# Splitting the last expert unit, its down projection, the final residual add and the output store into two token halves

A Trainium2 kernel in raw Bass, reviewed for correctness before it was run.

## The reference

~~~python
import numpy as np
import jax
import jax.numpy as jnp
def _softmax(x, axis=-1):
    return jax.nn.softmax(x, axis=axis)
def _gelu(x):
    return jax.nn.gelu(x, approximate=True)
def _silu(x):
    return jax.nn.silu(x)
def _sigmoid(x):
    return jax.nn.sigmoid(x)
def _layernorm(x, axis=-1, eps=1e-05):
    m = jnp.mean(x, axis=axis, keepdims=True)
    v = jnp.var(x, axis=axis, keepdims=True)
    return (x - m) / jnp.sqrt(v + eps)
def _scatter_add(tgt, idx, src, axis=0):
    return tgt.at[idx].add(src)
def _segment_sum(src, seg, n):
    return jax.ops.segment_sum(src, seg, n)
kernel_name = 'mk_xattn_ffn_d1_seqx_r8_74af0e'
def setup_inputs(seed: int=0):
    np.random.seed(seed)
    _w = jnp.asarray
    def _rec_inputs():
        import jax
        import jax.numpy as jnp
        _rk = jax.random.key(seed)
        x = -0.000125 + 0.9999 * jax.random.normal(jax.random.fold_in(_rk, 1), (4, 512, 128), jnp.float32)
        _lenS = 512 - jax.random.randint(jax.random.fold_in(_rk, 7), (4,), 0, max(1, 512 // 4) + 1, jnp.int32)
        _lenS2 = 77 - jax.random.randint(jax.random.fold_in(_rk, 8), (4,), 0, max(1, 77 // 4) + 1, jnp.int32)
        _ctx_768P = jax.random.normal(jax.random.fold_in(_rk, 11), (4, 16, 96), jnp.float32)
        _ctx_768c = jax.random.dirichlet(jax.random.fold_in(_rk, 511), 0.3 * jnp.ones((16,), jnp.float32), (4, 77))
        _ctx_768t = jnp.einsum('bsk,bkd->bsd', _ctx_768c, _ctx_768P)
        _ctx_768t = _ctx_768t * jax.lax.rsqrt(jnp.mean(jnp.square(_ctx_768t)) + 1e-12) * 0.953939
        ctx_768 = 0.00272024 + 0.999456 * (_ctx_768t + 0.3 * jax.random.normal(jax.random.fold_in(_rk, 611), (4, 77, 96), jnp.float32))
        return (x, ctx_768)
    x, ctx_768 = _rec_inputs()
    def _L0_xattn_setup():
        import jax, jax.numpy as jnp
        import numpy as np
        N_HEADS = 16
        DIM_EMBED = 128
        DIM_CROSS = 96
        DIM_HEAD = DIM_EMBED // N_HEADS
        key = jax.random.key(seed)
        ks = jax.random.split(key, 10)
        B, Sq, Sk = (8, 512, 77)
        s_e = 1.0 / np.sqrt(DIM_EMBED)
        s_c = 1.0 / np.sqrt(DIM_CROSS)
        return {'x': jax.random.normal(ks[0], (B, Sq, DIM_EMBED), jnp.float32), 'y': jax.random.normal(ks[1], (B, Sk, DIM_CROSS), jnp.float32), 'wq': jax.random.normal(ks[2], (DIM_EMBED, DIM_EMBED), jnp.float32) * s_e, 'bq': jax.random.normal(ks[3], (DIM_EMBED,), jnp.float32) * 0.01, 'wk': jax.random.normal(ks[4], (DIM_CROSS, DIM_EMBED), jnp.float32) * s_c, 'bk': jax.random.normal(ks[5], (DIM_EMBED,), jnp.float32) * 0.01, 'wv': jax.random.normal(ks[6], (DIM_CROSS, DIM_EMBED), jnp.float32) * s_c, 'bv': jax.random.normal(ks[7], (DIM_EMBED,), jnp.float32) * 0.01, 'wo': jax.random.normal(ks[8], (DIM_EMBED, DIM_EMBED), jnp.float32) * s_e, 'bo': jax.random.normal(ks[9], (DIM_EMBED,), jnp.float32) * 0.01}
    _L0_xattn_all = _L0_xattn_setup()
    _L0_xattn_in = {k: v for k, v in _L0_xattn_all.items() if k in ('wq', 'bq', 'wk', 'bk', 'wv', 'bv', 'wo', 'bo')}
    del _L0_xattn_all
    def _L0_ffn_setup():
        import jax, jax.numpy as jnp
        import numpy as np
        DIM = 128
        EXPERT_DIM = 64
        N_EXPERTS = 16
        TOPK = 2
        SHARED_HIDDEN = EXPERT_DIM * TOPK
        B, T = (4, 128)
        def _moe_forward(x, router_w, router_bias, up_proj, gate_proj, down_proj, sh_gate, sh_up, sh_down):
            Bb, Tt, D = x.shape
            flat = x.reshape(Bb * Tt, D)
            N = flat.shape[0]
            logits = flat @ router_w.T
            topk_scores, topk_idx = jax.lax.top_k(logits + router_bias, TOPK)
            topk_scores = jax.nn.softmax(topk_scores, axis=-1)
            combine = jnp.zeros((N, N_EXPERTS), flat.dtype)
            combine = combine.at[jnp.arange(N)[:, None], topk_idx].add(topk_scores)
            up_all = jnp.einsum('nd,kde->nke', flat, up_proj)
            gate_all = jnp.einsum('nd,kde->nke', flat, gate_proj)
            hidden = jax.nn.silu(gate_all) * up_all
            down_all = jnp.einsum('nke,ked->nkd', hidden, down_proj)
            out = jnp.einsum('nk,nkd->nd', combine, down_all)
            sh_hidden = jax.nn.silu(flat @ sh_gate.T) * (flat @ sh_up.T)
            out = out + sh_hidden @ sh_down.T
            return out.reshape(Bb, Tt, D)
        key = jax.random.key(seed)
        ks = jax.random.split(key, 9)
        std = 0.02
        return {'x': jax.random.normal(ks[0], (B, T, DIM), jnp.float32), 'router_w': jax.random.normal(ks[1], (N_EXPERTS, DIM), jnp.float32) * std, 'router_bias': jnp.zeros((N_EXPERTS,), jnp.float32), 'up_proj': jax.random.normal(ks[2], (N_EXPERTS, DIM, EXPERT_DIM), jnp.float32) * std, 'gate_proj': jax.random.normal(ks[3], (N_EXPERTS, DIM, EXPERT_DIM), jnp.float32) * std, 'down_proj': jax.random.normal(ks[4], (N_EXPERTS, EXPERT_DIM, DIM), jnp.float32) * std, 'sh_gate': jax.random.normal(ks[5], (SHARED_HIDDEN, DIM), jnp.float32) * std, 'sh_up': jax.random.normal(ks[6], (SHARED_HIDDEN, DIM), jnp.float32) * std, 'sh_down': jax.random.normal(ks[7], (DIM, SHARED_HIDDEN), jnp.float32) * std}
    _L0_ffn_all = _L0_ffn_setup()
    _L0_ffn_in = {k: v for k, v in _L0_ffn_all.items() if k in ('router_w', 'router_bias', 'up_proj', 'gate_proj', 'down_proj', 'sh_gate', 'sh_up', 'sh_down')}
    del _L0_ffn_all
    return {'x': x, 'ctx_768': ctx_768, 'L0_xattn_wq': _L0_xattn_in['wq'], 'L0_xattn_bq': _L0_xattn_in['bq'], 'L0_xattn_wk': _L0_xattn_in['wk'], 'L0_xattn_bk': _L0_xattn_in['bk'], 'L0_xattn_wv': _L0_xattn_in['wv'], 'L0_xattn_bv': _L0_xattn_in['bv'], 'L0_xattn_wo': _L0_xattn_in['wo'], 'L0_xattn_bo': _L0_xattn_in['bo'], 'L0_ffn_router_w': _L0_ffn_in['router_w'], 'L0_ffn_router_bias': _L0_ffn_in['router_bias'], 'L0_ffn_up_proj': _L0_ffn_in['up_proj'], 'L0_ffn_gate_proj': _L0_ffn_in['gate_proj'], 'L0_ffn_down_proj': _L0_ffn_in['down_proj'], 'L0_ffn_sh_gate': _L0_ffn_in['sh_gate'], 'L0_ffn_sh_up': _L0_ffn_in['sh_up'], 'L0_ffn_sh_down': _L0_ffn_in['sh_down']}
def reference(x, ctx_768, L0_xattn_wq, L0_xattn_bq, L0_xattn_wk, L0_xattn_bk, L0_xattn_wv, L0_xattn_bv, L0_xattn_wo, L0_xattn_bo, L0_ffn_router_w, L0_ffn_router_bias, L0_ffn_up_proj, L0_ffn_gate_proj, L0_ffn_down_proj, L0_ffn_sh_gate, L0_ffn_sh_up, L0_ffn_sh_down):
    import jax
    import jax.numpy as jnp
    def _L0_xattn_ref(x, y, wq, bq, wk, bk, wv, bv, wo, bo):
        import jax, jax.numpy as jnp
        import numpy as np
        N_HEADS = 16
        DIM_EMBED = 128
        DIM_CROSS = 96
        DIM_HEAD = DIM_EMBED // N_HEADS
        B, Sq, E = x.shape
        H, D = (N_HEADS, DIM_HEAD)
        q = (x @ wq + bq).reshape(B, Sq, H, D).transpose(0, 2, 1, 3)
        k = (y @ wk + bk).reshape(B, -1, H, D).transpose(0, 2, 1, 3)
        v = (y @ wv + bv).reshape(B, -1, H, D).transpose(0, 2, 1, 3)
        scores = jnp.einsum('bhqd,bhkd->bhqk', q, k) / jnp.sqrt(jnp.asarray(D, x.dtype))
        attn = jax.nn.softmax(scores, axis=-1)
        out = jnp.einsum('bhqk,bhkd->bhqd', attn, v)
        out = out.transpose(0, 2, 1, 3).reshape(B, Sq, E)
        return out @ wo + bo
    def _L0_ffn_ref(x, router_w, router_bias, up_proj, gate_proj, down_proj, sh_gate, sh_up, sh_down):
        import jax, jax.numpy as jnp
        import numpy as np
        DIM = 128
        EXPERT_DIM = 64
        N_EXPERTS = 16
        TOPK = 2
        SHARED_HIDDEN = EXPERT_DIM * TOPK
        B, T = (4, 128)
        def _moe_forward(x, router_w, router_bias, up_proj, gate_proj, down_proj, sh_gate, sh_up, sh_down):
            Bb, Tt, D = x.shape
            flat = x.reshape(Bb * Tt, D)
            N = flat.shape[0]
            logits = flat @ router_w.T
            topk_scores, topk_idx = jax.lax.top_k(logits + router_bias, TOPK)
            topk_scores = jax.nn.softmax(topk_scores, axis=-1)
            combine = jnp.zeros((N, N_EXPERTS), flat.dtype)
            combine = combine.at[jnp.arange(N)[:, None], topk_idx].add(topk_scores)
            up_all = jnp.einsum('nd,kde->nke', flat, up_proj)
            gate_all = jnp.einsum('nd,kde->nke', flat, gate_proj)
            hidden = jax.nn.silu(gate_all) * up_all
            down_all = jnp.einsum('nke,ked->nkd', hidden, down_proj)
            out = jnp.einsum('nk,nkd->nd', combine, down_all)
            sh_hidden = jax.nn.silu(flat @ sh_gate.T) * (flat @ sh_up.T)
            out = out + sh_hidden @ sh_down.T
            return out.reshape(Bb, Tt, D)
        return _moe_forward(x, router_w, router_bias, up_proj, gate_proj, down_proj, sh_gate, sh_up, sh_down)
    x = x + _L0_xattn_ref(_layernorm(x, axis=-1), ctx_768, L0_xattn_wq, L0_xattn_bq, L0_xattn_wk, L0_xattn_bk, L0_xattn_wv, L0_xattn_bv, L0_xattn_wo, L0_xattn_bo)
    x = x + _L0_ffn_ref(_layernorm(x, axis=-1), L0_ffn_router_w, L0_ffn_router_bias, L0_ffn_up_proj, L0_ffn_gate_proj, L0_ffn_down_proj, L0_ffn_sh_gate, L0_ffn_sh_up, L0_ffn_sh_down)
    return x
_drawn_inputs = setup_inputs
def setup_inputs(seed=0):
    import zlib
    import numpy as np
    out = dict(_drawn_inputs(seed))
    spreads = {'L0_ffn_router_bias': (0.0, 0.8)}
    factors = {'L0_xattn_bq': 8.0,
     'L0_xattn_bk': 8.0,
     'L0_xattn_bv': 6.443,
     'L0_xattn_bo': 5.852,
     'L0_ffn_router_w': 8.0,
     'L0_ffn_up_proj': 8.0,
     'L0_ffn_gate_proj': 8.0,
     'L0_ffn_down_proj': 8.0,
     'L0_ffn_sh_gate': 8.0,
     'L0_ffn_sh_up': 8.0,
     'L0_ffn_sh_down': 8.0}
    for name, (base, spread) in spreads.items():
        noise = np.random.default_rng([zlib.crc32(name.encode()), seed]).standard_normal(out[name].shape)
        drawn = base * np.exp(spread * noise) if base else spread * noise
        out[name] = jnp.asarray(drawn.astype(out[name].dtype))
    for name, factor in factors.items():
        out[name] = (out[name] * factor).astype(out[name].dtype)
    return out
~~~

## The kernel before

This version passed the check below.

Parts that the change does not touch are left out, as marked.

~~~python
from contextlib import ExitStack
import concourse.bass as bass
from concourse import mybir
F32 = mybir.dt.float32
F32R = mybir.dt.float32r
U32 = mybir.dt.uint32
ALU = mybir.AluOpType
ACT = mybir.ActivationFunctionType
AX = mybir.AxisListType
P = 128
QUAD = 32
EPS = 1e-5
def build(nc, x, ctx_t, wq, bq, wk, wv, wo, bo, router_t, router_bias, up, gate, down,
          sh_gate_t, sh_up_t, sh_down_t, consts, v_mask_c, out):
    B, S, D = x.shape
    H, HD = 16, D // 16
    G, HG = 4, 4
    SK = ctx_t.shape[2]
    C1 = ctx_t.shape[0]
    GK = HG * SK
    KC = [(0, 104), (104, 206), (206, 308)]
    NJ = len(KC)
    T = S // P
    E, _, F = up.shape
    NP = E // 2
    NU = NP + 1
    SCALE = float(HD) ** -0.5
    assert D == P and GK == KC[-1][1] and 2 * F == P and HG * HD == QUAD
    ctx = ExitStack()
    with ctx:
        def sb(name, shape, dt=F32):
            return ctx.enter_context(nc.sbuf_tensor(name, shape, dt))
        def sem(name):
            return ctx.enter_context(nc.semaphore(name))
        x_sb = sb("x_sb", [P, B, T, D])
        x_bo = sb("x_bo", [P, B, T, D])
        x2 = sb("x2", [P, B, T, D])
        ctx_sb = sb("ctx_sb", [C1, B, SK])
        ctx_rep = sb("ctx_rep", [C1, B, HG, SK])
# ... lines 40 to 55 left out
        rb_sb = sb("rb_sb", [P, E])
        wg_sb = sb("wg_sb", [P, NU, P])
        wu_sb = sb("wu_sb", [P, NU, P])
        wg_hi = sb("wg_hi", [P, NU, P], F32R)
        wg_lo = sb("wg_lo", [P, NU, P], F32R)
        wu_hi = sb("wu_hi", [P, NU, P], F32R)
        wu_lo = sb("wu_lo", [P, NU, P], F32R)
        wd_sb = sb("wd_sb", [P, NU, D])
        sel = sb("sel", [P, E, F], F32R)
        k_st = sb("k_st", [P, G, B * SK], F32R)
# ... lines 66 to 97 left out
        comb_t = sb("comb_t", [P, B * S], F32R)
        silu = sb("silu", [P, 2, S])
        hid_u = sb("hid_u", [P, 2, S])
        hid = sb("hid", [P, 3, S])
        y_sb = sb("y_sb", [P, 2, T, D])
        banks = [ctx.enter_context(nc.psum_tensor(f"bank{i}", [P, 512], F32)) for i in range(8)]
        po, pd = banks[6], banks[7]
        acc = pd
        names = ("consts", "v_mask", "ctx", "wk", "wv", "wq", "bq", "wo", "bo", "rw", "rb", "wgu", "wd")
        ld = {n: sem(f"ld_{n}") for n in names}
        ld_x = [sem(f"ld_x{b}") for b in range(B)]
        bank_ready = [sem(f"bank{k}_ready") for k in range(6)]
        dve_step = sem("dve_step")
        var_ready = [sem("var1_ready"), sem("var2_ready")]
# ... lines 112 to 149 left out
        silu_done = sem("silu_done")
        hid_u_done = sem("hid_u_done")
        hid_ready = sem("hid_ready")
        down_done = sem("down_done")
        y_ready = sem("y_ready")
        out_done = [sem("out_done_even"), sem("out_done_odd")]
        def projections(b):
            return [("norm", b, 0), ("xt", b, 0)] + [("q", b, g) for g in range(G)]
        def maxima(b):
            return [("sq", b, m) for m in range(T * G)]
        def place_maxima(b):
            return [("place_max", b, 0), ("max", b, 0)]
        def attention(b):
            steps = []
            for m in range(NJ * G):
                steps.append(("st", b, m))
                if m in (6, 10):
                    steps.append(("weigh", b, (m - 6) // G))
            return steps + [("weigh", b, NJ - 1), ("den_copy", b, 0)]
        def output(b):
            return [("den", b, 0), ("inv", b, 0), ("wo", b, 0), ("norm2", b, 0), ("x2t", b, 0), ("router", b, 0),
                    ("route", b, 0)]
        def combination(b):
            return [("gap_exp", b, 0), ("combine", b, 0), ("comb", b, 0)]
        def experts(n):
            steps = [("unit", n, 0)]
            for p in range(1, NU):
                steps += [("unit", n, p), ("down", n, p - 1)]
            return steps + [("down", n, NU - 1)]
        def weave(*tracks):
            placed = [(a + (z - a) * k / len(steps), n, step)
                      for n, (a, z, steps) in enumerate(tracks) for k, step in enumerate(steps)]
            return [step for _, _, step in sorted(placed, key=lambda x: x[:2])]
        PLAN = projections(0)[:1] + weave((0, 1, [("k", g, 0) for g in range(G)]), (.6, 1.3, projections(0)[1:2] + [("moments", 1, 0), ("k_bd", 0, 0)] + projections(0)[2:]))
        PLAN += weave((0, 1, maxima(0)), (0.0, 0.4, [("ctx_rep", b, 0) for b in range(B)]), (.3, .4, [("k_bd", 1, 0)]), (0, 1.2, projections(1)))
# ... lines 185 to 196 left out
        SINGLE = ("k", "v", "xt", "q", "max", "den", "inv", "wo", "x2t", "router", "comb", "sq", "st")
        uses, bank_of, count_of, before = [], {}, {}, {}
        last_on = [None] * 6
        filled = [0] * 6
        for kind, b, g in PLAN:
            for use in ([("gate", b, g), ("up", b, g), ("spread", b, g)][:3 if g > 0 else 2] if kind == "unit" else
                        [(kind, b, g)] if kind in SINGLE else []):
                k = len(uses) % 6
                before[use] = last_on[k]
                last_on[k] = use
                filled[k] += 1
                bank_of[use], count_of[use] = k, filled[k]
                uses.append(use)
        def bank(*use):
            return banks[bank_of[use]]
        def filled_by(*use):
            return bank_ready[bank_of[use]], count_of[use]
        def released(kind, b, g):
            if kind == "up":
                return (hid_u_done, b * NP + g) if g > 0 else (hid_ready, b * NU + 1)
            return {"k": (k_st_ready, b + 1), "v": (v_bd_ready, b + 1), "comb": (comb_t_ready, b + 1),
                    "den": (den_inv_ready, b + 1), "xt": (xt_lo_ready, b + 1), "q": (q_lo_ready, b * G + g + 1),
                    "inv": (inv_t_ready, b + 1), "wo": (x2_ready, b + 1), "x2t": (x2t_lo_ready, b + 1),
                    "max": (q_max_ready, (b + 1) * G), "router": (router_read, b + 1),
                    "sq": (max_done, b * T * G + g + 1), "st": (exp_done, b * NJ * G + g + 1),
                    "gate": (silu_done, b * NU + g + 1), "spread": (hid_ready, b * NU + g + 1)}[kind]
        weighed_before = {n: sum(1 for s in PLAN[:PLAN.index(("down", n, 0))] if s[0] == "den_copy")
                          for n in range(B)}
        stored_before = {b: sum(1 for s in PLAN[:PLAN.index(("weigh", b, 0))] if s[0] == "store")
                         for b in range(B)}
        def quads(g):
            return [a for a in range(4) if a != g]
        block = ctx.enter_context(nc.Block())
        @block.sync
        def _(sp):
            sp.dma_start(ctx_sb[:], ctx_t).then_inc(ld["ctx"], 16)
            sp.dma_start(wk_sb[:], wk).then_inc(ld["wk"], 16)
            sp.dma_start(cst[:], consts).then_inc(ld["consts"], 16)
            sp.dma_start(bq_sb[:], bq).then_inc(ld["bq"], 16)
            sp.dma_start(wv_sb[:], wv).then_inc(ld["wv"], 16)
            sp.dma_start(v_mask[:], v_mask_c).then_inc(ld["v_mask"], 16)
            for b in range(1, B):
                sp.dma_start(x_sb[:, b], x[b].rearrange("(t p) d -> p t d", p=P)).then_inc(ld_x[b], 16)
            sp.dma_start(bo_sb[:], bo.partition_broadcast(P)).then_inc(ld["bo"], 16)
            sp.dma_start(wo_sb[:], wo).then_inc(ld["wo"], 16)
            sp.dma_start(rw_sb[:], router_t).then_inc(ld["rw"], 16)
            sp.dma_start(rb_sb[:], router_bias.partition_broadcast(P)).then_inc(ld["rb"], 16)
            sp.dma_start(wg_sb[:, 1:NU, :].rearrange("p n (a f) -> p (n a) f", a=2),
                         gate.rearrange("e d f -> d e f")).then_inc(ld["wgu"], 16)
            sp.dma_start(wg_sb[:, 0, :], sh_gate_t).then_inc(ld["wgu"], 16)
            sp.dma_start(wu_sb[:, 1:NU, :].rearrange("p n (a f) -> p (n a) f", a=2),
                         up.rearrange("e d f -> d e f")).then_inc(ld["wgu"], 16)
            sp.dma_start(wu_sb[:, 0, :], sh_up_t).then_inc(ld["wgu"], 16)
            sp.dma_start(wd_sb[:, 1:NU, :], down.rearrange("(n a) f d -> (a f) n d", a=2)).then_inc(ld["wd"], 16)
            sp.dma_start(wd_sb[:, 0, :], sh_down_t).then_inc(ld["wd"], 16)
            for n in range(B):
                sp.wait_ge(y_ready, n + 1)
                sp.dma_start(out[n].rearrange("(t p) d -> p t d", p=P), y_sb[:, n % 2])\
                    .then_inc(out_done[n % 2], 16)
            sp.wait_ge(out_done[0], 16 * (B // 2))
            sp.wait_ge(out_done[1], 16 * (B // 2))
        @block.gpsimd
        def _(pool):
            def inverse_root(which, n):
                pool.wait_ge(stats_ready[which], n + 1)
                nc.gpsimd.tensor_scalar(var_eps[:, which], mean_var[:, which, :, 1], EPS, None, ALU.add)\
                    .then_inc(var_ready[which], 1)
                pool.wait_ge(var_ready[which], n + 1)
                nc.gpsimd.tensor_tensor(rstd[:, which], var_eps[:, which], minus_half[:], ALU.pow)\
                    .then_inc(rstd_ready[which], 1)
            def expand_k(b):
                for g in range(G):
                    if b == 0:
                        pool.wait_ge(k_st_ready, g + 1)
                    keys = k_st[:, g, b * SK:(b + 1) * SK].bitcast(F32)
                    nc.gpsimd.tensor_tensor(
                        k_bd[:, g, b].rearrange("p (h k) -> p h k", h=HG),
                        keys.unsqueeze(1).to_broadcast([P, HG, SK]),
                        k_mask[:, g].unsqueeze(2).to_broadcast([P, HG, SK]), ALU.mult).then_inc(k_bd_ready, 1)
            def add_bo(b):
                pool.wait_ge(ld_x[b], 16)
                nc.gpsimd.tensor_tensor(x_bo[:, b], x_sb[:, b], bo_sb[:].unsqueeze(1).to_broadcast([P, T, D]),
                                        ALU.add).then_inc(x_bo_ready, 1)
            nc.gpsimd.memset(minus_half[:], -0.5).then_inc(zeroed, 1)
            nc.gpsimd.memset(max_st[:].bitcast(F32), 0.0).then_inc(zeroed, 1)
            nc.gpsimd.memset(comb_st[:].bitcast(F32), 0.0).then_inc(zeroed, 1)
            pool.wait_ge(zeroed, 3)
            inverse_root(0, 0)
            for kind, b, g in PLAN:
                if kind == "moments":
# ... lines 287 to 309 left out
        def _(act):
            def copy_bank(dst, *use, done):
                act.wait_ge(*filled_by(*use))
                nc.scalar.activation(dst, bank(*use)[:, 0:dst.shape[-1]], ACT.Copy).then_inc(done, 1)
            act.dma_start(x_sb[:, 0], x[0].rearrange("(t p) d -> p t d", p=P)).then_inc(ld_x[0], 16)
            act.dma_start(wq_sb[:], wq).then_inc(ld["wq"], 16)
            for kind, b, g in PLAN:
# ... lines 317 to 320 left out
                elif kind == "q":
                    act.wait_ge(*filled_by("q", b, g))
                    if b == 0:
                        act.wait_ge(ld["bq"], 16)
                    nc.scalar.activation(q_st[:, b % 2, g], bank("q", b, g)[:, 0:S], ACT.Identity,
                                         bias=bq_sb[:, g:g + 1]).then_inc(q_hi_ready, 1)
                elif kind == "ctx_rep":
                    nc.scalar.activation(ctx_rep[:, b], ctx_sb[:, b].unsqueeze(1).to_broadcast([C1, HG, SK]),
                                         ACT.Copy).then_inc(ctx_rep_ready, 1)
                elif kind == "max":
                    act.wait_ge(*filled_by("max", b, 0))
                    for g in range(G):
                        a = slice(QUAD * g, QUAD * (g + 1))
                        nc.scalar.activation(q_st[a, b % 2, g], bank("max", b, 0)[a, 0:S], ACT.Copy)\
                            .then_inc(q_max_ready, 1)
                elif kind == "st":
                    e = b * NJ * G + g
                    rows = KC[g // G][1] - KC[g // G][0]
                    act.wait_ge(*filled_by("st", b, g))
                    if e >= 8:
                        act.wait_ge(pv_done, (e - 8) // G + 1)
                    nc.scalar.activation(probs[0:rows, e % 8], bank("st", b, g)[0:rows, :], ACT.Exp,
                                         scale=SCALE).then_inc(exp_done, 1)
                elif kind == "den_copy":
                    act.wait_ge(pv_done, NJ * (b + 1))
                    if b > 0:
                        act.wait_ge(*filled_by("den", b - 1, 0))
                    nc.scalar.activation(den_sb[:], pd[:], ACT.Copy).then_inc(den_copied, 1)
                elif kind == "inv":
# ... lines 350 to 362 left out
                elif kind == "unit":
                    u = b * NU + g
                    act.wait_ge(*filled_by("gate", b, g))
                    if u >= 2:
                        act.wait_ge(*released("up", *divmod(u - 2, NU)))
                    nc.scalar.activation(silu[:, u % 2], bank("gate", b, g)[:], ACT.Silu).then_inc(silu_done, 1)
        @block.vector
        def _(dve):
            steps = [0]
            def chain(ins):
                ins.then_inc(dve_step, 1)
                steps[0] += 1
                dve.wait_ge(dve_step, steps[0])
            def moments(which, n, src):
                for t in range(T):
                    ins = nc.vector.bn_stats(stats[:, which, t], src[:, n, t])
                chain(ins)
                for t in range(T):
                    ins = nc.vector.bn_aggr(mean_var[:, which, t], stats[:, which, t])
                ins.then_inc(stats_ready[which], 1)
            def normalise(which, n, src):
                dve.wait_ge(rstd_ready[which], n + 1)
                if n > 0:
                    dve.wait_ge(*filled_by(("xt", "x2t")[which], n - 1, 0))
                for t in range(T):
                    ins = nc.vector.tensor_scalar(xn[:, which, t], src[:, n, t], mean_var[:, which, t, 0:1],
                                                  rstd[:, which, t:t + 1], ALU.subtract, ALU.mult)
                ins.then_inc(xn_ready[which], 1)
            def low_part(dst, hi, *use, hi_ready, done):
                dve.wait_ge(hi_ready, use[1] + 1)
                nc.vector.tensor_tensor(dst, bank(*use)[:, 0:S], hi.bitcast(F32), ALU.subtract).then_inc(done, 1)
            def expert(n, p):
                u = n * NU + p
                dve.wait_ge(silu_done, u + 1)
                dve.wait_ge(*filled_by("up", n, p))
                if u >= 3:
                    dve.wait_ge(down_done, u - 2)
                if p > 0:
                    nc.vector.tensor_tensor(hid_u[:, u % 2], bank("up", n, p)[:], silu[:, u % 2], ALU.mult)\
                        .then_inc(hid_u_done, 1)
                    dve.wait_ge(hid_u_done, n * NP + p)
                    dve.wait_ge(*filled_by("spread", n, p))
                    nc.vector.tensor_tensor(hid[:, u % 3], bank("spread", n, p)[:], hid_u[:, u % 2], ALU.mult)\
                        .then_inc(hid_ready, 1)
                else:
                    nc.vector.tensor_tensor(hid[:, u % 3], bank("up", n, p)[:], silu[:, u % 2], ALU.mult)\
                        .then_inc(hid_ready, 1)
            def route(b):
                dve.wait_ge(*filled_by("router", b, 0))
                if b == 0:
                    dve.wait_ge(ld["rb"], 16)
                parts = bank("router", b, 0)[:, 0:T * 2 * E].rearrange("p (t a e) -> p t a e", a=2, e=E)
                chain(nc.vector.tensor_tensor(logits[:], parts[:, :, 0], rb_sb[:].unsqueeze(1)
                                              .to_broadcast([P, T, E]), ALU.add))
                nc.vector.tensor_tensor(logits[:], parts[:, :, 1], logits[:], ALU.add).then_inc(router_read, 1)
                dve.wait_ge(router_read, b + 1)
                for t in range(T):
                    ins = nc.vector.max(top_v[:, t], logits[:, t])
                chain(ins)
                nc.vector.tensor_tensor(gap[:], top_v[:, :, 1], top_v[:, :, 0], ALU.subtract)\
                    .then_inc(gap_ready, 1)
                for t in range(T):
                    ins = nc.vector.max_index(top_i[:, t], top_v[:, t], logits[:, t])
                chain(ins)
                chain(nc.vector.tensor_copy(top_f[:], top_i[:, :, 0:2]))
                nc.vector.tensor_tensor(
                    picked[:], iota.unsqueeze(1).to_broadcast([P, 2 * T, E])
                    .rearrange("p (t a) e -> p t a e", a=2),
                    top_f[:].unsqueeze(3).to_broadcast([P, T, 2, E]), ALU.is_equal).then_inc(picked_ready, 1)
            def combine_weights(b):
                dve.wait_ge(gap_exp_ready, b + 1)
                chain(nc.vector.tensor_scalar(gap_sum[:], gap_exp[:], 1.0, None, ALU.add))
                chain(nc.vector.reciprocal(top_w[:, :, 0], gap_sum[:]))
                chain(nc.vector.tensor_tensor(top_w[:, :, 1], gap_exp[:], top_w[:, :, 0], ALU.mult))
                dve.wait_ge(picked_ready, b + 1)
                chain(nc.vector.tensor_tensor(picked[:], picked[:],
                                              top_w[:].unsqueeze(3).to_broadcast([P, T, 2, E]), ALU.mult))
                chain(nc.vector.tensor_tensor(combine[:], picked[:, :, 0], picked[:, :, 1], ALU.add))
                chain(nc.vector.tensor_copy(comb_st[:, :, 0:E], combine[:]))
                nc.vector.tensor_tensor(comb_st[:, :, QUAD:QUAD + E], combine[:],
                                        comb_st[:, :, 0:E].bitcast(F32), ALU.subtract).then_inc(comb_st_ready, 1)
            def row_maximum(b, m):
                t, g = m // G, m % G
                if b > 0 and m == 0:
                    dve.wait_ge(max_st_ready, b)
                dve.wait_ge(*filled_by("sq", b, m))
                nc.vector.tensor_reduce(neg_max[:, t, g * HG:(g + 1) * HG],
                                        bank("sq", b, m)[:, 0:GK].rearrange("p (h k) -> p h k", h=HG),
                                        AX.X, ALU.max, negate=True).then_inc(max_done, 1)
            def place_maximum(b):
                dve.wait_ge(max_done, (b + 1) * T * G)
                if b > 0:
                    dve.wait_ge(*filled_by("max", b - 1, 0))
                heads = neg_max[:].rearrange("p t (g h) -> p t g h", g=G)
                placed = max_st[:].rearrange("p t (g c) -> p t g c", g=G)
                chain(nc.vector.tensor_copy(placed[:, :, :, 0:HG], heads))
                nc.vector.tensor_tensor(placed[:, :, :, HG:2 * HG], heads, placed[:, :, :, 0:HG].bitcast(F32),
                                        ALU.subtract).then_inc(max_st_ready, 1)
            def store(n):
                dve.wait_ge(down_done, (n + 1) * NU)
                if n >= 2:
                    dve.wait_ge(out_done[n % 2], 16 * (n // 2))
                nc.vector.tensor_tensor(y_sb[:, n % 2].rearrange("p t d -> p (t d)"), acc[:],
                                        x2[:, n].rearrange("p t d -> p (t d)"), ALU.add).then_inc(y_ready, 1)
            dve.wait_ge(ld_x[0], 16)
            moments(0, 0, x_sb)
            dve.wait_ge(ld["wq"], 16)
            chain(nc.vector.tensor_copy(wq_hi[:], wq_sb[:]))
            nc.vector.tensor_tensor(wq_lo[:], wq_sb[:], wq_hi[:].bitcast(F32), ALU.subtract).then_inc(wq_split, 1)
            dve.wait_ge(zeroed, 3)
            for kind, b, g in PLAN:
                if kind == "k":
                    a = slice(QUAD * quads(b)[2], QUAD * quads(b)[2] + QUAD)
                    dve.wait_ge(k_hi_ready, b + 1)
                    nc.vector.tensor_tensor(k_st[a, b], bank("k", b, 0)[a, 0:B * SK], k_st[a, b].bitcast(F32),
                                            ALU.subtract).then_inc(k_st_ready, 1)
                elif kind == "v":
                    if b == 0:
                        dve.wait_ge(ld["v_mask"], 16)
                    dve.wait_ge(*filled_by("v", b, 0))
                    for j, (a, z) in enumerate(KC):
                        ins = nc.vector.tensor_tensor(v_bd[0:z - a, b, j], v_mask[0:z - a, j],
                                                      bank("v", b, 0)[0:z - a, j * D:(j + 1) * D], ALU.mult)
                    ins.then_inc(v_bd_ready, 1)
                elif kind == "moments":
                    dve.wait_ge(ld_x[b], 16)
                    moments(0, b, x_sb)
                elif kind == "norm":
                    normalise(0, b, x_sb)
                elif kind == "xt":
                    low_part(xt_lo[:], xt_hi[:], "xt", b, 0, hi_ready=xt_hi_ready, done=xt_lo_ready)
                elif kind == "q":
                    a = slice(QUAD * quads(g)[1], QUAD * quads(g)[1] + QUAD)
                    dve.wait_ge(q_hi_ready, b * G + g + 1)
                    nc.vector.scalar_tensor_tensor(
                        out=q_st[a, b % 2, g], in0=bank("q", b, g)[a, 0:S], scalar=bq_sb[a, g:g + 1],
                        in1=q_st[a, b % 2, g].bitcast(F32), op0=ALU.add, op1=ALU.subtract).then_inc(q_lo_ready, 1)
                elif kind == "sq":
                    row_maximum(b, g)
                elif kind == "place_max":
                    place_maximum(b)
                elif kind == "den":
                    dve.wait_ge(*filled_by("den", b, 0))
                    nc.vector.reciprocal(den_inv[:].rearrange("p t h -> p (t h)"),
                                         bank("den", b, 0)[:].rearrange("p (n d) -> p n d", d=HD)[:, :, 0])\
                        .then_inc(den_inv_ready, 1)
                    dve.wait_ge(den_inv_ready, b + 1)
# ... lines 510 to 512 left out
                elif kind == "inv":
                    dve.wait_ge(inv_t_ready, b + 1)
                    nc.vector.tensor_tensor(att_t[:], po[:], inv_t[:], ALU.mult).then_inc(att_ready, 1)
                elif kind == "wo":
                    dve.wait_ge(*filled_by("wo", b, 0))
                    dve.wait_ge(x_bo_ready, b + 1)
                    nc.vector.tensor_tensor(x2[:, b].rearrange("p t d -> p (t d)"), bank("wo", b, 0)[:],
                                            x_bo[:, b].rearrange("p t d -> p (t d)"), ALU.add)\
                        .then_inc(x2_ready, 1)
                    dve.wait_ge(x2_ready, b + 1)
                    moments(1, b, x2)
                elif kind == "norm2":
                    normalise(1, b, x2)
                elif kind == "x2t":
                    low_part(x2t_lo[:, b * S:(b + 1) * S], x2t_hi[:, b * S:(b + 1) * S], "x2t", b, 0,
# ... lines 528 to 539 left out
                elif kind == "store":
                    store(b)
        @block.tensor
        def _(pe):
            def take(*use):
                if before[use]:
                    pe.wait_ge(*released(*before[use]))
                return banks[bank_of[use]], bank_ready[bank_of[use]]
            def transposes(src, *use):
                ps, ready = take(*use)
                for t in range(T):
                    ins = nc.tensor.transpose(ps[:, t * P:(t + 1) * P], src(t), ident)
                ins.then_inc(ready, 1)
            def gate_up(n, p):
                tok = slice(n * S, (n + 1) * S)
                for kind, hi, lo in (("gate", wg_hi, wg_lo), ("up", wu_hi, wu_lo)):
                    ps, ready = take(kind, n, p)
                    nc.tensor.matmul(ps[:], hi[:, p], x2t_hi[:, tok], start=True, stop=False)
                    nc.tensor.matmul(ps[:], hi[:, p], x2t_lo[:, tok], start=False, stop=False)
                    nc.tensor.matmul(ps[:], lo[:, p], x2t_hi[:, tok], start=False, stop=True).then_inc(ready, 1)
                if p > 0:
                    ps, ready = take("spread", n, p)
                    if p == 1:
                        pe.wait_ge(comb_t_ready, n + 1)
                    nc.tensor.matmul(ps[:], sel[:, 2 * p - 2:2 * p].rearrange("p e f -> p (e f)"),
                                     comb_t[:, tok], start=True, stop=True).then_inc(ready, 1)
            def down_proj(n, p):
                u = n * NU + p
                if p == 0:
                    pe.wait_ge(den_copied, weighed_before[n])
                    if n > 0:
                        pe.wait_ge(y_ready, n)
                pe.wait_ge(hid_ready, u + 1)
                for t in range(T):
                    ins = nc.tensor.matmul(acc[:, t * D:(t + 1) * D], hid[:, u % 3, t * P:(t + 1) * P],
                                           wd_sb[:, p], start=(p == 0 and t == 0), stop=(p == NU - 1),
                                           skip_group_check=True)
                ins.then_inc(down_done, 1)
            pe.wait_ge(ld["ctx"], 16)
            pe.wait_ge(ld["wk"], 16)
            for kind, b, g in PLAN:
                if kind == "k":
                    ps, ready = take("k", b, 0)
                    nc.tensor.matmul(ps[:, 0:B * SK], wk_sb[:, b], ctx_sb[:].rearrange("c b k -> c (b k)"),
                                     start=True, stop=True).then_inc(ready, 1)
                elif kind == "xt":
                    if b == 0:
                        pe.wait_ge(ld["consts"], 16)
                    pe.wait_ge(xn_ready[0], b + 1)
                    transposes(lambda t: xn[:, 0, t], "xt", b, 0)
                elif kind == "v":
                    ps, ready = take("v", b, 0)
                    pe.wait_ge(ctx_rep_ready, b + 1)
                    if b == 0:
                        pe.wait_ge(ld["wv"], 16)
                    for j, (a, z) in enumerate(KC):
                        ins = nc.tensor.matmul(ps[0:z - a, j * D:(j + 1) * D],
                                               ctx_rep[:, b].rearrange("c h k -> c (h k)")[:, a:z], wv_sb[:],
                                               start=True, stop=True)
                    ins.then_inc(ready, 1)
                elif kind == "q":
                    ps, ready = take("q", b, g)
                    if b == 0 and g == 0:
                        pe.wait_ge(wq_split, 1)
                    pe.wait_ge(xt_hi_ready, b + 1)
                    nc.tensor.matmul(ps[:, 0:S], wq_hi[:, g], xt_hi[:], start=True, stop=False)
                    nc.tensor.matmul(ps[:, 0:S], wq_lo[:, g], xt_hi[:], start=False, stop=False)
                    pe.wait_ge(xt_lo_ready, b + 1)
                    nc.tensor.matmul(ps[:, 0:S], wq_hi[:, g], xt_lo[:], start=False, stop=True).then_inc(ready, 1)
                elif kind == "sq":
                    t, gr = g // G, g % G
                    ps, ready = take("sq", b, g)
                    if t == 0:
                        pe.wait_ge(q_lo_ready, b * G + gr + 1)
                        pe.wait_ge(k_bd_ready, b * G + gr + 1)
                    nc.tensor.matmul(ps[:, 0:GK], q_st[:, b % 2, gr, t * P:(t + 1) * P], k_bd[:, gr, b],
                                     start=True, stop=True).then_inc(ready, 1)
                elif kind == "max":
                    pe.wait_ge(max_st_ready, b + 1)
                    transposes(lambda t: max_st[:, t].bitcast(F32), "max", b, 0)
                elif kind == "st":
# ... lines 621 to 623 left out
                    if j == 0:
                        pe.wait_ge(q_max_ready, b * G + gr + 1)
                    nc.tensor.matmul(ps[0:z - a, :], k_bd[:, gr, b, a:z], q_st[:, b % 2, gr],
                                     start=True, stop=True).then_inc(ready, 1)
                elif kind == "weigh":
                    a, z = KC[g]
                    if g == 0:
# ... lines 631 to 634 left out
                        if stored_before[b]:
                            pe.wait_ge(y_ready, stored_before[b])
                    for out_ps, lhs in ((po, v_bd[0:z - a, b, g]), (pd, v_mask[0:z - a, g])):
                        for gr in range(G):
                            e = b * NJ * G + g * G + gr
                            pe.wait_ge(exp_done, e + 1)
                            q = slice(QUAD * gr, QUAD * (gr + 1))
                            ins = nc.tensor.matmul(out_ps[q, :], lhs[:, q], probs[0:z - a, e % 8],
                                                   start=(g == 0), stop=(g == NJ - 1))
                    ins.then_inc(pv_done, 1)
                elif kind == "den":
                    pe.wait_ge(den_copied, b + 1)
# ... lines 647 to 650 left out
                elif kind == "wo":
# ... lines 652 to 655 left out
                    for t in range(T):
                        ins = nc.tensor.matmul(ps[:, t * D:(t + 1) * D], att_t[:, t * P:(t + 1) * P], wo_sb[:],
                                               start=True, stop=True)
                    ins.then_inc(ready, 1)
                elif kind == "x2t":
                    pe.wait_ge(xn_ready[1], b + 1)
                    transposes(lambda t: xn[:, 1, t], "x2t", b, 0)
                elif kind == "router":
# ... lines 664 to 668 left out
                    for t in range(T):
                        tok = slice(b * S + t * P, b * S + (t + 1) * P)
                        nc.tensor.matmul(ps[:, t * 2 * E:t * 2 * E + E], x2t_lo[:, tok], rw_st[:, 0],
                                         start=True, stop=False, skip_group_check=True)
                        ins = nc.tensor.matmul(ps[:, t * 2 * E:(t + 1) * 2 * E], x2t_hi[:, tok],
                                               rw_st[:].rearrange("p a e -> p (a e)"), start=False, stop=True,
                                               skip_group_check=True)
                    ins.then_inc(ready, 1)
                elif kind == "comb":
                    pe.wait_ge(comb_st_ready, b + 1)
                    transposes(lambda t: comb_st[:, t].bitcast(F32), "comb", b, 0)
                elif kind == "unit":
                    if b == 0 and g == 0:
                        pe.wait_ge(w_lo_ready, 2)
                        pe.wait_ge(sel_ready, 1)
# ... lines 684 to 687 left out
_ARGS = ["x", "ctx_t", "wq", "bq", "wk", "wv", "wo", "bo", "router_t", "router_bias", "up", "gate", "down",
         "sh_gate_t", "sh_up_t", "sh_down_t", "consts", "v_mask"]
def kernel(**inputs):
# ... lines 691 to 695 left out
    B, SK, C = y.shape
    D = x.shape[2]
    E = a["up_proj"].shape[0]
    QUAD, G, HG, P = 32, 4, 4, 128
    HD = D // (G * HG)
# ... lines 701 to 706 left out
    for g in range(G):
        cols = slice(QUAD * g, QUAD * (g + 1))
        for a4 in range(4):
            here = slice(QUAD * a4, QUAD * (a4 + 1))
            if a4 != g:
                wq[:, g, here] = a["wq"][:, cols]
                bq[here, g] = a["bq"][cols]
                wk[:C, g, here] = a["wk"][:, cols]
                wk[C, g, here] = a["bk"][cols]
            else:
                wk[C, g, here] = 1.0
    wv = np.concatenate([a["wv"], a["bv"][None]], 0)
# ... lines 719 to 725 left out
    v_mask = np.zeros((P, len(chunks), D), x.dtype)
    for j, (lo, hi) in enumerate(chunks):
        for r in range(hi - lo):
            v_mask[r, j] = (np.arange(D) % QUAD) // HD == (lo + r) // SK
# ... lines 730 to 732 left out
    iota = np.tile(np.arange(E, dtype=x.dtype), (P, 1))
    consts = np.concatenate([np.eye(P, dtype=x.dtype), k_mask.reshape(P, -1), pair_rows, iota], 1)
    laid = {
        "x": x, "ctx_t": ctx_t, "wq": wq, "bq": bq, "wk": wk, "wv": wv, "wo": a["wo"], "bo": a["bo"],
        "router_t": a["router_w"].T, "router_bias": a["router_bias"], "up": a["up_proj"], "gate": a["gate_proj"],
        "down": a["down_proj"], "sh_gate_t": a["sh_gate"].T, "sh_up_t": a["sh_up"].T, "sh_down_t": a["sh_down"].T,
        "consts": consts, "v_mask": v_mask,
# ... lines 740 to 742 left out
    for name in _ARGS:
        arr = np.ascontiguousarray(laid[name])
        arrays[f"in_{name}"] = arr
        aps.append(nc.dram_tensor(f"in_{name}", arr.shape, mybir.dt.from_np(arr.dtype), kind="ExternalInput").ap())
    aps.append(nc.dram_tensor("out_y", x.shape, F32, kind="ExternalOutput").ap())
    build(nc, *aps)
    r = run_bass_kernel_spmd(nc, [arrays], core_ids=[0])
    return r.results[0]["out_y"]
~~~

## The change

The end of the kernel is a serial chain: the last expert product, the last down projection, the residual add and the output DMA. The change cuts that chain into two halves of 256 tokens for the final unit only, so that the tensor engine, the vector engine and the output DMA can work on different halves at once. A helper `shares(u)` returns two slices for unit `B * NU - 1` and one full slice for every other unit. The semaphore targets grow by `k`, so each consumer waits for its own half.

~~~diff
--- before.py
+++ after.py
@@ -223,8 +223,10 @@
         weighed_before = {n: sum(1 for s in PLAN[:PLAN.index(("down", n, 0))] if s[0] == "den_copy")
                           for n in range(B)}
         stored_before = {b: sum(1 for s in PLAN[:PLAN.index(("weigh", b, 0))] if s[0] == "store")
                          for b in range(B)}
+        def shares(u):
+            return [slice(0, S // 2), slice(S // 2, S)] if u == B * NU - 1 else [slice(0, S)]
         def quads(g):
             return [a for a in range(4) if a != g]
         block = ctx.enter_context(nc.Block())
         @block.sync
@@ -249,13 +251,15 @@
             sp.dma_start(wu_sb[:, 0, :], sh_up_t).then_inc(ld["wgu"], 16)
             sp.dma_start(wd_sb[:, 1:NU, :], down.rearrange("(n a) f d -> (a f) n d", a=2)).then_inc(ld["wd"], 16)
             sp.dma_start(wd_sb[:, 0, :], sh_down_t).then_inc(ld["wd"], 16)
             for n in range(B):
-                sp.wait_ge(y_ready, n + 1)
-                sp.dma_start(out[n].rearrange("(t p) d -> p t d", p=P), y_sb[:, n % 2])\
-                    .then_inc(out_done[n % 2], 16)
+                for k, tok in enumerate(shares((n + 1) * NU - 1)):
+                    sp.wait_ge(y_ready, n + 1 + k)
+                    tiles = slice(tok.start // P, tok.stop // P)
+                    sp.dma_start(out[n].rearrange("(t p) d -> p t d", p=P)[:, tiles], y_sb[:, n % 2, tiles])\
+                        .then_inc(out_done[n % 2], 16)
             sp.wait_ge(out_done[0], 16 * (B // 2))
-            sp.wait_ge(out_done[1], 16 * (B // 2))
+            sp.wait_ge(out_done[1], 16 * (B // 2 + 1))
         @block.gpsimd
         def _(pool):
             def inverse_root(which, n):
                 pool.wait_ge(stats_ready[which], n + 1)
@@ -396,18 +400,19 @@
                 dve.wait_ge(silu_done, u + 1)
                 dve.wait_ge(*filled_by("up", n, p))
                 if u >= 3:
                     dve.wait_ge(down_done, u - 2)
-                if p > 0:
-                    nc.vector.tensor_tensor(hid_u[:, u % 2], bank("up", n, p)[:], silu[:, u % 2], ALU.mult)\
-                        .then_inc(hid_u_done, 1)
-                    dve.wait_ge(hid_u_done, n * NP + p)
-                    dve.wait_ge(*filled_by("spread", n, p))
-                    nc.vector.tensor_tensor(hid[:, u % 3], bank("spread", n, p)[:], hid_u[:, u % 2], ALU.mult)\
-                        .then_inc(hid_ready, 1)
-                else:
+                if p == 0:
                     nc.vector.tensor_tensor(hid[:, u % 3], bank("up", n, p)[:], silu[:, u % 2], ALU.mult)\
                         .then_inc(hid_ready, 1)
+                for k, tok in enumerate(shares(u) if p > 0 else []):
+                    nc.vector.tensor_tensor(hid_u[:, u % 2, tok], bank("up", n, p)[:, tok], silu[:, u % 2, tok],
+                                            ALU.mult).then_inc(hid_u_done, 1)
+                    dve.wait_ge(hid_u_done, n * NP + p + k)
+                    if k == 0:
+                        dve.wait_ge(*filled_by("spread", n, p))
+                    nc.vector.tensor_tensor(hid[:, u % 3, tok], bank("spread", n, p)[:, tok], hid_u[:, u % 2, tok],
+                                            ALU.mult).then_inc(hid_ready, 1)
             def route(b):
                 dve.wait_ge(*filled_by("router", b, 0))
                 if b == 0:
                     dve.wait_ge(ld["rb"], 16)
@@ -458,13 +463,15 @@
                 chain(nc.vector.tensor_copy(placed[:, :, :, 0:HG], heads))
                 nc.vector.tensor_tensor(placed[:, :, :, HG:2 * HG], heads, placed[:, :, :, 0:HG].bitcast(F32),
                                         ALU.subtract).then_inc(max_st_ready, 1)
             def store(n):
-                dve.wait_ge(down_done, (n + 1) * NU)
                 if n >= 2:
                     dve.wait_ge(out_done[n % 2], 16 * (n // 2))
-                nc.vector.tensor_tensor(y_sb[:, n % 2].rearrange("p t d -> p (t d)"), acc[:],
-                                        x2[:, n].rearrange("p t d -> p (t d)"), ALU.add).then_inc(y_ready, 1)
+                for k, tok in enumerate(shares((n + 1) * NU - 1)):
+                    dve.wait_ge(down_done, (n + 1) * NU + k)
+                    nc.vector.tensor_tensor(y_sb[:, n % 2].rearrange("p t d -> p (t d)")[:, tok], acc[:, tok],
+                                            x2[:, n].rearrange("p t d -> p (t d)")[:, tok], ALU.add)\
+                        .then_inc(y_ready, 1)
             dve.wait_ge(ld_x[0], 16)
             moments(0, 0, x_sb)
             dve.wait_ge(ld["wq"], 16)
             chain(nc.vector.tensor_copy(wq_hi[:], wq_sb[:]))
@@ -568,14 +575,15 @@
                 if p == 0:
                     pe.wait_ge(den_copied, weighed_before[n])
                     if n > 0:
                         pe.wait_ge(y_ready, n)
-                pe.wait_ge(hid_ready, u + 1)
-                for t in range(T):
-                    ins = nc.tensor.matmul(acc[:, t * D:(t + 1) * D], hid[:, u % 3, t * P:(t + 1) * P],
-                                           wd_sb[:, p], start=(p == 0 and t == 0), stop=(p == NU - 1),
-                                           skip_group_check=True)
-                ins.then_inc(down_done, 1)
+                for k, tok in enumerate(shares(u)):
+                    pe.wait_ge(hid_ready, u + 1 + k)
+                    for t in range(tok.start // P, tok.stop // P):
+                        ins = nc.tensor.matmul(acc[:, t * D:(t + 1) * D], hid[:, u % 3, t * P:(t + 1) * P],
+                                               wd_sb[:, p], start=(p == 0 and t == 0), stop=(p == NU - 1),
+                                               skip_group_check=True)
+                    ins.then_inc(down_done, 1)
             pe.wait_ge(ld["ctx"], 16)
             pe.wait_ge(ld["wk"], 16)
             for kind, b, g in PLAN:
                 if kind == "k":
~~~

## The check

The check is the build for the chip, then a run in the instruction-level simulator with its race detector on. The run must end, and the outputs must be finite and agree with the reference within bounds. The ways it can end:

A. it passes
B. a data race: two accesses to the same memory (SBUF, PSUM or DRAM) that nothing orders, a PSUM bank conflict among them
C. a semaphore race: a wait that different increments can meet, or an increment or clear that is not ordered with a wait and can change what the wait sees
D. deadlock or hang: instructions wait on each other for ever, whether the build finds the cycle, the simulator stops, or the run times out
E. NaN or inf turns up in an output or on the way
F. wrong values: finite, but they differ from the reference by more than the check allows
G. a read of memory that was never written or still holds another tile's data, or an access out of bounds
H. the build refuses the kernel: no space, an operand or instruction that the hardware rules do not allow, or a check of the builder such as low-precision accumulation
I. the chip stops the program with an error

## The review, before the run

The constants are B=4, S=512, T=4, D=P=128, NP=8 and NU=9. Only u=35 (n=3, p=8) has two shares, `0:256` and `256:512`. Every other unit has one share with k=0 and keeps its old waits.

**Semaphore counts.**
- `hid_ready`: 35 increments come from u=0..34 and two from u=35, 37 in all. PE waits for 36 and then 37 (`u + 1 + k`). The `released` targets stay at or below 36.
- `hid_u_done`: 24 increments from n=0..2, then 7, then 2. The last waits are `n * NP + p + k` = 32 and 33, both reached.
- `down_done`: 37 in all. `store(3)` waits for 36 and 37. `expert` waits for at most u-2 = 33.
- `y_ready`: 5 in all. SP waits for 1, 2, 3, 4, 5. PE waits for at most n = 3 before a down projection.
- `out_done[1]`: 16 from n=1 and 32 from n=3, which matches `16 * (B // 2 + 1)` = 48. The DVE wait for 16 at n=3 can only be met by n=1's DMA, because n=3's DMAs wait on `y_ready`, which comes later. The two final DMAs share a semaphore, but the only later wait needs their full sum.

No deadlock appears. DVE issues both halves of `hid` before `store`, and PE needs only those.

**SBUF buffers.**
- `hid[:, 2]` was last read by unit 32, and `down_done` ≥ 33 covers that read.
- Each `hid_u` half is waited on before it is read.
- The `y_sb[:, 1]` halves are disjoint: SP reads tiles 0:2 while DVE writes columns 256:512. The earlier n=1 transfer is closed by `out_done[1]` ≥ 16.

**Shapes.** D equals P, so the token slice 0:256 is also columns t=0,1 of `acc`, `x2` and `y_sb`. Slicing the rearranged views and `[:, tiles]` gives matching shapes.

**PSUM accumulation.** `start` is still set only at p=0, t=0, so the split last unit clears no bits. Each column block still gets one matmul per unit, so the values are unchanged.

**PSUM banks.** This is the doubtful place. `acc = pd` is `banks[7]`, one [P, 512] fp32 tensor, exactly one 2 KiB bank. The old `store` waited for `down_done, (n + 1) * NU`, after which PE had no matmul of that batch left for that bank. The new k=0 add waits for `down_done` ≥ 36, which means only the matmuls for t=0,1 are finished. It then reads `acc[:, tok]` with columns 0:256. PE's k=1 matmuls write `acc[:, t * D:(t + 1) * D]` for t=2,3, in the same bank and on all 128 partitions. They wait only for `hid_ready` ≥ 37.

DVE raises `hid_ready` to 37 with its last `hid` product, and its next data instruction is the k=0 add. No wait puts that add after the second pair of matmuls, or those matmuls after the add.

The overlap is also likely in time. The two first-half matmuls run while DVE does two 256-column products from PSUM, so `down_done` is probably 36 already when `hid_ready` reaches 37. The PE writes and the DVE read of bank 7 then start almost together.

Disjoint columns do not help. The Trainium skill's page "PSUM — Partial Sum Buffer" says that a TensorE write and a VectorE access to the same bank and quadrant at once raise a collision, disjoint columns included, and asks for ordering by bank rather than by address.

The rest of the visible code keeps to that rule. `take` waits for the last reader of a whole bank, ACT and DVE take turns on the `q` bank through `q_hi_ready`, and PE waits for `y_ready` before it reuses `acc`. So the previous pass does not show that same-bank overlap is tolerated.

The other split reads are safe. The `up` and `spread` banks of unit 35 are complete before DVE reads them, and PE is then writing only other banks.

The least trusted place is `store(3)` at k=0 against `down_proj(3, 8)` at k=1. The remaining doubt is whether the detector works by bank or by byte; by byte, the version would pass.

Chances: A 21%, B 73%, C 2%, D 1%, E 0.5%, F 1%, G 0.5%, H 0.5%, I 0.5%.

Forecast: B

## The result

The version failed with a data race.

~~~text
PsumBankConflict: PSUM bank conflict (core 0): PE WRITE(bank7) and the earlier DVE READ(bank7) both use PSUM bank 7, partitions 0-31, and nothing orders them: the earlier instruction is DVE instruction #382 and engine PE is only synchronized with DVE instructions through #381. Two engines may not access one 2048-byte PSUM bank within the same 32-partition quadrant at the same time, reads included and whether or not their bytes overlap (here partitions 0-127 on DVE and 0-127 on PE): the bank is one single-ported RAM per partition and the hardware does not arbitrate. On trn2 the NEFF runs to completion and NRT reports TRAINIUM_NC_ERROR_TYPE_PSUM_COLLISION (NRT_EXEC_COMPLETED_WITH_ERR, code 1004), a colliding read can return corrupted data and a colliding Activation or DVE write is mostly dropped; measured for every pairing of a PE write, an Activation read or write and a DVE read or write in one block, clean across quadrants and across banks. Order the two with a semaphore wait, or put them on different banks. (neuron-cc's scheduler fences such pairs, in a pass concourse does not run; Tile serializes the accesses to each PSUM bank.)
Prior Instruction I-1306 : DVE TensorTensor wait:S[down_done]>=36 out=[dt.float32@y_sb_set+512:[[1024, 128], [1, 256]]] in=[dt.float32@bank7_set:[[512, 128], [1, 256]], dt.float32@x2_set+1536:[[2048, 128], [1, 256]]] op=AluOpType.add  update:S[y_ready]++1
Current Instruction I-2669 :  PE Matmult wait:S[hid_ready]>=37 out=[dt.float32@bank7_set+256:[[512, 128], [1, 128]]] in=[dt.float32@wd_sb_set+1024:[[1152, 128], [1, 128]], dt.float32@hid_set+1280:[[1536, 128], [1, 128]]] start_tensor_calc=False stop_tensor_calc=True tile_size=(128, 128) tile_position=(0, 0) 
~~~

## The repair

A later version passed the same check. Against the failing version:

~~~diff
--- before.py
+++ after.py
@@ -96,19 +96,18 @@
         combine = sb("combine", [P, T, E])
         comb_st = sb("comb_st", [P, T, P], F32R)
         comb_t = sb("comb_t", [P, B * S], F32R)
         silu = sb("silu", [P, 2, S])
         hid_u = sb("hid_u", [P, 2, S])
         hid = sb("hid", [P, 3, S])
         y_sb = sb("y_sb", [P, 2, T, D])
         banks = [ctx.enter_context(nc.psum_tensor(f"bank{i}", [P, 512], F32)) for i in range(8)]
         po, pd = banks[6], banks[7]
-        acc = pd
         names = ("consts", "v_mask", "ctx", "wk", "wv", "wq", "bq", "wo", "bo", "rw", "rb", "wgu", "wd")
         ld = {n: sem(f"ld_{n}") for n in names}
         ld_x = [sem(f"ld_x{b}") for b in range(B)]
         bank_ready = [sem(f"bank{k}_ready") for k in range(6)]
         dve_step = sem("dve_step")
         var_ready = [sem("var1_ready"), sem("var2_ready")]
         rstd_ready = [sem("rstd1_ready"), sem("rstd2_ready")]
         picked_ready = sem("picked_ready")
         zeroed = sem("zeroed")
@@ -220,18 +219,20 @@
                     "max": (q_max_ready, (b + 1) * G), "router": (router_read, b + 1),
                     "sq": (max_done, b * T * G + g + 1), "st": (exp_done, b * NJ * G + g + 1),
                     "gate": (silu_done, b * NU + g + 1), "spread": (hid_ready, b * NU + g + 1)}[kind]
         weighed_before = {n: sum(1 for s in PLAN[:PLAN.index(("down", n, 0))] if s[0] == "den_copy")
                           for n in range(B)}
         stored_before = {b: sum(1 for s in PLAN[:PLAN.index(("weigh", b, 0))] if s[0] == "store")
                          for b in range(B)}
         def shares(u):
             return [slice(0, S // 2), slice(S // 2, S)] if u == B * NU - 1 else [slice(0, S)]
+        def acc_of(n, t):
+            return po if n == B - 1 and t >= T // 2 else pd
         def quads(g):
             return [a for a in range(4) if a != g]
         block = ctx.enter_context(nc.Block())
         @block.sync
         def _(sp):
             sp.dma_start(ctx_sb[:], ctx_t).then_inc(ld["ctx"], 16)
             sp.dma_start(wk_sb[:], wk).then_inc(ld["wk"], 16)
             sp.dma_start(cst[:], consts).then_inc(ld["consts"], 16)
             sp.dma_start(bq_sb[:], bq).then_inc(ld["bq"], 16)
@@ -462,19 +463,20 @@
                 placed = max_st[:].rearrange("p t (g c) -> p t g c", g=G)
                 chain(nc.vector.tensor_copy(placed[:, :, :, 0:HG], heads))
                 nc.vector.tensor_tensor(placed[:, :, :, HG:2 * HG], heads, placed[:, :, :, 0:HG].bitcast(F32),
                                         ALU.subtract).then_inc(max_st_ready, 1)
             def store(n):
                 if n >= 2:
                     dve.wait_ge(out_done[n % 2], 16 * (n // 2))
                 for k, tok in enumerate(shares((n + 1) * NU - 1)):
                     dve.wait_ge(down_done, (n + 1) * NU + k)
-                    nc.vector.tensor_tensor(y_sb[:, n % 2].rearrange("p t d -> p (t d)")[:, tok], acc[:, tok],
+                    nc.vector.tensor_tensor(y_sb[:, n % 2].rearrange("p t d -> p (t d)")[:, tok],
+                                            acc_of(n, tok.start // P)[:, tok],
                                             x2[:, n].rearrange("p t d -> p (t d)")[:, tok], ALU.add)\
                         .then_inc(y_ready, 1)
             dve.wait_ge(ld_x[0], 16)
             moments(0, 0, x_sb)
             dve.wait_ge(ld["wq"], 16)
             chain(nc.vector.tensor_copy(wq_hi[:], wq_sb[:]))
             nc.vector.tensor_tensor(wq_lo[:], wq_sb[:], wq_hi[:].bitcast(F32), ALU.subtract).then_inc(wq_split, 1)
             dve.wait_ge(zeroed, 3)
             for kind, b, g in PLAN:
@@ -570,23 +572,26 @@
                         pe.wait_ge(comb_t_ready, n + 1)
                     nc.tensor.matmul(ps[:], sel[:, 2 * p - 2:2 * p].rearrange("p e f -> p (e f)"),
                                      comb_t[:, tok], start=True, stop=True).then_inc(ready, 1)
             def down_proj(n, p):
                 u = n * NU + p
                 if p == 0:
                     pe.wait_ge(den_copied, weighed_before[n])
                     if n > 0:
                         pe.wait_ge(y_ready, n)
+                    if n == B - 1:
+                        pe.wait_ge(att_ready, B)
                 for k, tok in enumerate(shares(u)):
                     pe.wait_ge(hid_ready, u + 1 + k)
                     for t in range(tok.start // P, tok.stop // P):
-                        ins = nc.tensor.matmul(acc[:, t * D:(t + 1) * D], hid[:, u % 3, t * P:(t + 1) * P],
-                                               wd_sb[:, p], start=(p == 0 and t == 0), stop=(p == NU - 1),
+                        ins = nc.tensor.matmul(acc_of(n, t)[:, t * D:(t + 1) * D], hid[:, u % 3, t * P:(t + 1) * P],
+                                               wd_sb[:, p], start=(p == 0 and (t == 0 or acc_of(n, t) is not acc_of(n, t - 1))),
+                                               stop=(p == NU - 1),
                                                skip_group_check=True)
                     ins.then_inc(down_done, 1)
             pe.wait_ge(ld["ctx"], 16)
             pe.wait_ge(ld["wk"], 16)
             for kind, b, g in PLAN:
                 if kind == "k":
                     ps, ready = take("k", b, 0)
                     nc.tensor.matmul(ps[:, 0:B * SK], wk_sb[:, b], ctx_sb[:].rearrange("c b k -> c (b k)"),
                                      start=True, stop=True).then_inc(ready, 1)
~~~

## Which parts matter

Each of these was run through the same check:

- only the part of the repair at lines 229 to 229 (from `def quads(g):`) of the failing version: failed with a data race, as before
- only the part of the repair at lines 579 to 579 (from `for k, tok in enumerate(shares(u)):`) of the failing version: failed with a data race, as before
- the repair without its part at lines 105 to 105 (from `acc = pd`) of the failing version: passed the check
- the repair without its part at lines 579 to 579 (from `for k, tok in enumerate(shares(u)):`) of the failing version: passed the check

## Why

**The fault.** `banks[7]` is one [P, 512] fp32 tensor, which fills one 2 KiB bank. It is named `pd`, and `acc = pd` makes it the accumulator of every down projection. The change split the last unit, u = 35 (n = 3, p = 8), and its store into columns 0:256 and 256:512. Both halves stayed in that bank.

Order of events at the end of the run:

1. DVE writes the first half of `hid` and raises `hid_ready` to 36. PE then issues the matmuls for t = 0, 1, and the t = 1 matmul raises `down_done` to 36.
2. DVE writes the second half of `hid` and raises `hid_ready` to 37.
3. DVE's next data instruction is the first add of `store(3)`. It waits on `dve.wait_ge(down_done, (n + 1) * NU + k)` = 36 and reads `acc[:, tok]`, columns 0:256 of bank 7.
4. PE's matmuls for t = 2, 3 wait on `pe.wait_ge(hid_ready, u + 1 + k)` = 37 and write columns 256:512 of bank 7.

Nothing orders 3 against 4. The add waits for the first two matmuls only. The last two wait for a DVE instruction that comes before the add.

The message says this: PE is synchronised through DVE #381, and the read is #382. The offsets fit as well. `hid_set+1280` is 2·512 + 256, which is slot 35 % 3 = 2 at t = 2. `wd_sb_set+1024` is p = 8, `bank7_set+256` is t = 2, and `x2_set+1536` is n = 3.

The bytes do not overlap. The rule goes by bank and 32-partition quadrant, and both accesses cover partitions 0-127.

In the version before, `store` waited for every matmul of the batch. For n > 0, PE waits on `y_ready` before it reuses the bank.

**What the repair does.** `acc_of(n, t)` returns `po` (bank 6) for the last batch at t ≥ 2 and `pd` (bank 7) otherwise. `down_proj` and `store` both use it.

The first add now reads bank 7 after `down_done` 36, when no bank 7 matmul remains. The second half accumulates in bank 6 and is read after `down_done` 37. This cures the fault and leaves the two halves free to overlap: the conflicting accesses are now in different banks.

The new `start` term belongs to the move. For n = 3, p = 0 it is true at t = 2 too, because bank 6 needs its own first matmul. Without it, t = 2 and 3 would meet the written-bits and data that the `weigh` matmuls left in `po`. Leaving that term out was not run.

**What is not needed.** The runs decide two parts.

- The repair passed with `acc = pd` left in, so deleting it is tidying.
- The repair passed without `pe.wait_ge(att_ready, B)`, and that wait alone still failed. An order already exists: DVE reads `po` at `inv`, then runs `norm2`, and PE's `x2t` waits for `xn_ready[1]` before the last batch's expert work.

The definition of `acc_of` alone also failed, since nothing calls it.

**Not settled.** What remains is `acc_of`, its use in `store`, and its use with the `start` term in `down_proj`. Those three together, without both optional parts, were not run; each optional part was dropped singly. A smaller fix would be to make the first add wait for `down_done` 37 too, which gives up the overlap of that add with the last matmuls. Not run.

## On a chip

Yes, if the two accesses meet in time: the Trainium skill's page "PSUM — Partial Sum Buffer" reports that a TensorE write and a VectorE read of one bank and quadrant raise a collision with status 1004 even at disjoint columns, and that the colliding read mostly returns wrong data. Here that would be the first half of the last batch's output. Whether they would overlap in a given run on a chip is not shown, since what the tool found in this run is a missing order, not a measured overlap.

## The review in hindsight

The review was right and named the exact pair. The deciding step was to compare the two waits: "The new k=0 add waits for `down_done` ≥ 36, which means only the matmuls for t=0,1 are finished", against matmuls that "wait only for `hid_ready` ≥ 37". It then noted that the DVE instruction raising `hid_ready` to 37 comes just before the add, which is the #381 and #382 of the message.

It also judged the pair by bank and quadrant instead of by column, and asked whether the earlier pass showed that same-bank overlap was tolerated. It found that the rest of the visible code orders by bank.

Its estimate that the two accesses "start almost together" is not confirmed by the output, but the forecast does not need it, because the message faults the missing order between two accesses to one bank and quadrant. The semaphore counts it closed as safe are supported by the repaired version, which leaves those targets as they are and passes.

## What to carry to other kernels

When a change splits a PSUM consumer so that it starts on one half while TensorE still writes the other, check which bank each half lives in. Disjoint columns of one bank still conflict between engines in the same 32-partition quadrant. For each early read, check that a wait orders it against every other engine's access to that bank and quadrant, the later writes included. If the later half moves to another bank, check as well that the earlier uses of that bank are finished before the first new write, that no other accumulation group is open there, and that its first matmul there has `start=True`. A wait whose meaning shrinks from "all done" to "my half done", as `down_done` ≥ 36 did here with its number unchanged, can drop the ordering that covered the rest of the bank.
